# A change to a kernel

A Trainium2 kernel in raw Bass. Each change is traced through the code before it is run; then its result is given, and at the end why.

## The inputs

From the reference program:

~~~python
kernel_name = 'mk_adaln_ffn_d1_seqx_r4_9f8172'
~~~

The reference program's inputs, by name, type and shape:

~~~text
x: float32 [64, 64, 1024]
itok_B_8_3872: int32 [64]
L0_cond_log_dt: float32 [64]
L0_cond_C: float32 [64, 64, 2]
L0_cond_log_A_real: float32 [64, 64]
L0_cond_A_imag: float32 [64, 64]
L0_cond_D: float32 [64]
L0_ffn_A: float32 [64, 16, 1024]
L0_ffn_B: float32 [64, 1024, 16]
L0_ffn_Wr: float32 [64, 1024]
~~~

## The kernel

This version passes the check below. Parts that the changes do not touch are left out, as marked.

~~~python
from contextlib import ExitStack
import concourse.bass as bass
from concourse import mybir
P = 128
B, H, L = 64, 64, 1024
N = 64
E, R = 64, 16
D = L
ER = E * R
HT = P // B
TILES = H // HT
NC = L // P
NE = ER // P
EW = ER + E
HALF = 512
# ... lines 16 to 18 left out
FED = NC - 1
MIDDLE = 4
NS = FED * B
QUAD, PAIR = 32, 16
SWAP = [(i + PAIR) % QUAD for i in range(QUAD)]
# ... lines 24 to 26 left out
NEG = -3.0e38
F32 = mybir.dt.float32
F32R = mybir.dt.float32r
I32 = mybir.dt.int32
BF16 = mybir.dt.bfloat16
ALU = mybir.AluOpType
ACT = mybir.ActivationFunctionType
ROUND = 12582912.0
LOG2E = 1.4426950408889634
LN2_HI, LN2_LO = 0.693359375, -2.12194440e-4
INV_2PI = 0.15915494309189535
TWO_PI_1, TWO_PI_2, TWO_PI_3 = 6.28125, 0.0019350051879882812, 3.0199159819e-07
TWO_PI, PI = 6.2831850, 3.1415925
def build(nc, xt, x, length, parameters, a_t, b_t, wr_t, out):
    def rows(array, t, i):
        return bass.AP(array.tensor, t * (HT * L) + i * L, [[H * L, B], [1, L]])
    def shifted_rows(i, source=None, first=0, count=P):
# ... lines 44 to 52 stand in the diff
        def sb(name, shape, dt=F32, where=ctx):
            return where.enter_context(nc.sbuf_tensor(name, shape, dt))
        def ps(name, shape):
            return ctx.enter_context(nc.psum_tensor(name, shape, F32))
        def sem(name):
            return ctx.enter_context(nc.semaphore(name))
        def in_place(name, shape):
            with ExitStack() as loaded:
                arrived = sb(name + "_in", shape, where=loaded)
            return arrived, sb(name + "_lo", shape, F32R)
        a_hi = sb("a_hi", [P, NC, EW], F32R)
        a_in, a_lo = in_place("a", [P, NC, EW])
        b_in, b_lo = in_place("b", [P, NE, D])
        xt_in, xt_lo = in_place("xt", [P, HT, NC * B])
        t_hi, t_lo = sb("t_hi", [P, HT, P], F32R), sb("t_lo", [P, HT, P], F32R)
        args, turned = sb("args", [P, HT, 2, W]), sb("turned", [P, HT, 2, W])
        decay = sb("decay", [P, HT, W])
# ... lines 70 to 74 left out
        z = sb("z", [P, FED, HT, B])
        swapped, part = sb("swapped", [P, HT, B]), sb("part", [P, HT, B])
        y_m = sb("y_m", [P, NC, P])
        y_hi, y_lo = sb("y_hi", [P, NC, P], F32R), sb("y_lo", [P, NC, P], F32R)
# ... lines 79 to 81 left out
        mask = sb("mask", [P, NC, B], BF16)
# ... lines 83 to 96 left out
        with ExitStack() as early:
# ... lines 98 to 100 left out
            len_i, len_f = scratch("len_i", [P, B], I32), scratch("len_f", [P, B])
            pos_i, pos_f = scratch("pos_i", [P, NC], I32), scratch("pos_f", [P, NC])
# ... lines 103 to 112 left out
        logs, aim, cc = par[:, 0:2, :], par[:, 2, :], par[:, 3:5, :]
        z_hi, z_lo = sb("z_hi", [P, FED, HT, B], F32R), sb("z_lo", [P, FED, HT, B], F32R)
        xt_hi = sb("xt_hi", [P, HT, NC * B], F32R)
        square_sb = sb("square_sb", [P, ER])
        square_in = sb("square_in", [P, HT * P])
        row_in = sb("row_in", [P, HT, P], F32R)
        imaginary = sb("imaginary", [P, 1])
        real_only = sb("real_only", [P, 1])
        conv_ps = [ps(f"conv_ps{i}", [P, NC * B]) for i in range(HT)]
        h_ps = ps("h_ps", [P, 2, HALF])
        turn_ps = ps("turn_ps", [P, 2, HALF])
        out_ps = ps("out_ps", [P, 2, HALF])
        H_PARTS = [(turn_ps[:, 0, 0:EW - 768], 768, EW - 768, ER - 768),
                   (h_ps[:, 1, 0:384], 384, 384, 384), (h_ps[:, 0, 0:384], 0, 384, 384)]
        scores = turn_ps[:, 0, ER - 768:EW - 768]
        in_ps = h_ps[:, 0, 0:HT * P].rearrange("p (h s) -> p h s", h=HT)
        k_ps = h_ps[:, 1, 0:HT * P].rearrange("p (h s) -> p h s", h=HT)
        in_ps_1 = out_ps[:, 0, 0:HT * P].rearrange("p (h s) -> p h s", h=HT)
        k_ps_1 = out_ps[:, 1, 0:HT * P].rearrange("p (h s) -> p h s", h=HT)
        conv_0 = [out_ps[:, n, :].rearrange("p (h c b) -> p h c b", h=HT, b=B) for n in range(2)]
        x_last = xt_in[:, :, :].rearrange("p h n -> p (h n)")
        ENDS = [(out_ps[:, 0, :], slice(0, HALF)), (out_ps[:, 1, 0:HALF // 2], slice(HALF, HALF + HALF // 2)),
                (h_ps[:, 0, 0:HALF // 2], slice(HALF + HALF // 2, D))]
        HALVES = [(out_ps[:, half, :], slice(half * HALF, (half + 1) * HALF)) for half in range(2)]
        s_par, s_len, s_xt, s_x, s_out, s_t = (sem(n) for n in ("s_par", "s_len", "s_xt", "s_x", "s_out", "s_t"))
        s_w = [sem(f"s_w{i}") for i in range(1 + NC + NE)]
        s_iota, s_ident, s_calc, s_zeroed = sem("s_iota"), sem("s_ident"), sem("s_calc"), sem("s_zeroed")
        s_minus, s_rest_ps, s_blo, s_conv0, s_ym0 = (sem(n) for n in ("s_minus", "s_rest_ps", "s_blo", "s_conv0", "s_ym0"))
        s_mask, s_rates, s_tanh, s_turns, s_sins, s_far, s_farwave = (
            sem(n) for n in ("s_mask", "s_rates", "s_tanh", "s_turns", "s_sins", "s_far", "s_farwave"))
        s_whi, s_wlo = sem("s_whi"), sem("s_wlo")
        s_theta, s_whole, s_args, s_sine, s_decay, s_powers, s_other, s_raw = (
            sem(n) for n in ("s_theta", "s_whole", "s_args", "s_sine", "s_decay", "s_powers", "s_other", "s_raw"))
        s_rhi, s_rswap, s_row, s_ones, s_ohi, s_olo, s_turned, s_inhi, s_inlo, s_kps, s_kcopy, s_kdone = (
            sem(n) for n in ("s_rhi", "s_rswap", "s_row", "s_ones", "s_ohi", "s_olo", "s_turned", "s_inhi", "s_inlo", "s_kps", "s_kcopy", "s_kdone"))
        s_thi, s_tlo, s_xhi, s_xlo, s_near = (sem(n) for n in ("s_thi", "s_tlo", "s_xhi", "s_xlo", "s_near"))
        s_fed, s_first, s_swap, s_part, s_state, s_zhi, s_zlo = (
            sem(n) for n in ("s_fed", "s_first", "s_swap", "s_part", "s_state", "s_zhi", "s_zlo"))
# ... lines 151 to 157 stand in the diff
        loads = [(wr_t, a_in[:, :, ER:EW], a_hi[:, :, ER:EW], a_lo[:, :, ER:EW])]
        loads += [(a_t[:, c, :], a_in[:, c, 0:ER], a_hi[:, c, 0:ER], a_lo[:, c, 0:ER]) for c in range(NC)]
        FIRST_B = len(loads)
        loads += [(b_t[:, c, :], b_in[:, c, :], b_hi[:, c, :], b_lo[:, c, :]) for c in range(NE)]
        EARLY = [FIRST_B + c for c in (4, 5)]
        MIDST = [FIRST_B + c for c in (6, 7, 3, 2, 1, 0)]
        LATE = list(range(FIRST_B))
        REST_PS = [turn_ps, h_ps]
        HIGH = EARLY + MIDST + LATE
        LAGGED = EXACT + 1
        LOOP, END = LAGGED + 1, TILES - 3
        JM = P // QUAD
        TURNED = LAGGED + 3
        ROWED = LAGGED + 2
        block = ctx.enter_context(nc.Block())
        @block.sync
        def _(sp):
            def load_weights(i):
                source, arrived, _, _ = loads[i]
                sp.dma_start(arrived, source).then_inc(s_w[i], 16)
            def load_x(t):
                sp.dma_start(xt_in[:, :, :], xt[bass.ds(t, 1), :, :].rearrange("t p n -> (t p) n")).then_inc(s_xt, 16)
            def fetch_rows(t):
                for i in range(HT):
                    sp.dma_start(x_in[i * B:(i + 1) * B, :], rows(x, t, i)).then_inc(s_x, 16)
            def load_near(t):
                sp.wait_ge(s_kdone, t + 1)
                for i in range(HT):
                    sp.dma_start(t_lo[:, i, :].bitcast(F32), shifted_rows(i)).then_inc(s_t, 16)
            for quad in range(P // QUAD):
                first = quad * QUAD
                sp.dma_start(par[first:first + PAIR, :, :], parameters[quad * PAIR:(quad + 1) * PAIR, :, :]).then_inc(s_par, 16)
            sp.dma_start(xt_in[:, :, :], xt[0, :, :]).then_inc(s_xt, 16)
            for i in EARLY:
                load_weights(i)
# ... lines 193 to 200 stand in the diff
            load_x(1)
            for i in MIDST[2:]:
                load_weights(i)
            fetch_rows(0)
            load_near(1)
            sp.wait_ge(s_near, 2)
            load_x(2)
            def next_x(t):
                sp.wait_ge(s_near, t)
                load_x(t)
            def store_rows(t):
                sp.wait_ge(s_o, 2 * t + 2)
                for i in range(HT):
                    sp.dma_start(rows(out, t, i), x_in[i * B:(i + 1) * B, :]).then_inc(s_out, 16)
            def next_rows(t):
                sp.wait_ge(s_out, HT * 16 * t)
                fetch_rows(t)
            def send_powers(t):
                sp.wait_ge(s_insquares, t + 1 - TURNED)
                sp.dma_start(moved_in, square_in[:, :]).then_inc(s_inaway, 16)
            def bring_powers(t):
                sp.wait_ge(s_inaway, 16 * (t + 1 - TURNED))
                for jm in range(JM):
                    source = bass.AP(moved_in.tensor, jm * (HT * P // JM), [[HT * P, QUAD], [QUAD * HT * P, JM], [1, HT * P // JM]])
                    sp.dma_start(square_in[jm * QUAD:(jm + 1) * QUAD, :].rearrange("r (q f) -> r q f", q=JM), source).then_inc(s_inback, 16)
            def move_squares(t):
                sp.wait_ge(s_squares, t + 1 - LAGGED)
                sp.dma_start(moved, square_sb[:, :]).then_inc(s_away, 16)
                sp.wait_ge(s_away, 16 * (t + 1 - LAGGED))
                for jm in range(JM):
                    source = bass.AP(moved.tensor, jm * (ER // JM), [[ER, QUAD], [QUAD * ER, JM], [1, ER // JM]])
                    sp.dma_start(square_sb[jm * QUAD:(jm + 1) * QUAD, :].rearrange("r (q f) -> r q f", q=JM), source).then_inc(s_back, 16)
# ... lines 233 to 256 left out
            with sp.Fori(LOOP, END) as t:
# ... lines 258 to 260 left out
            sp.wait_ge(s_near, TILES)
            for i in range(HT):
                sp.dma_start(x_last[i * B:(i + 1) * B, :], rows(x, TILES - 1, i)).then_inc(s_xlast, 16)
            step(TILES - 1, prep=False, conv=False, table=False)
            for n, (_, columns) in enumerate(ENDS):
                sp.wait_ge(s_o, 2 * (TILES - 1) + n + 1)
                sp.dma_start(rows(out, TILES - 1, 0)[:, columns], x_last[0:B, columns]).then_inc(s_out, 16)
            sp.wait_ge(s_out, 16 * HT * (TILES - 1 + len(ENDS)))
        @block.gpsimd
        def _(pool):
            pool.iota(row_i[:, :], pattern=[[0, 1]], base=0, channel_multiplier=1).then_inc(s_iota, 1)
            pool.iota(grid_i[:, :], pattern=[[1, W]], base=0, channel_multiplier=0).then_inc(s_iota, 1)
            pool.iota(pos_i[:, :], pattern=[[P, NC]], base=0, channel_multiplier=1).then_inc(s_iota, 1)
# ... lines 274 to 282 left out
        @block.scalar
        def _(act):
# ... lines 285 to 288 left out
            def low_weights(n):
                act.wait_ge(s_rest_ps, n + 1)
                _, _, _, lo = loads[EARLY[n]]
                for half in range(2):
                    act.activation(lo[:, half * HALF:(half + 1) * HALF], REST_PS[n][:, half, :], ACT.Copy).then_inc(s_blo, 1)
# ... lines 294 to 308 left out
            def high_out(t):
                act.wait_ge(s_raw, HT * t + HT)
                act.wait_ge(s_conv, HT * t)
                act.activation(o_hi[:, :, :], out_raw[:, :, :], ACT.Copy).then_inc(s_ohi, 1)
                if isinstance(t, int) and t < ROWED:
                    return
                if not (isinstance(t, int) and t == ROWED):
                    act.wait_ge(s_kps, t)
                act.activation(row_in[:, :, :], out_raw[:, :, 0:P], ACT.Copy, scale=real_only[:, :]).then_inc(s_rhi, 1)
            def high_moved_in(t):
                act.wait_ge(s_inback, JM * 16 * (t + 1 - TURNED))
                act.wait_ge(s_fed, HT * t)
                act.activation(in_hi[:, :, :].rearrange("p h (q x) -> p h q x", q=JM),
                               square_in[:, :].rearrange("p (q h x) -> p h q x", q=JM, h=HT), ACT.Copy).then_inc(s_inhi, 1)
            def high_in(t):
                act.wait_ge(s_turned, t + 1)
                act.activation(in_hi[:, :, :], in_ps, ACT.Copy).then_inc(s_inhi, 1)
            def whole_in(t, source):
                act.wait_ge(s_turned, t + 1)
                act.activation(in_whole[:, :, :], source, ACT.Copy).then_inc(s_inhi, 1)
            def copy_k(t, source=k_ps):
                act.wait_ge(s_kps, t + 1)
# ... lines 331 to 337 stand in the diff
            def high_near(t):
                act.wait_ge(s_t, HT * 16 * t)
                act.activation(t_hi[:, :, :], t_lo[:, :, :].bitcast(F32), ACT.Copy).then_inc(s_thi, 1)
            def high_z(t):
                act.wait_ge(s_state, HT * (FED - 1) * (t + 1))
                act.activation(z_hi[:, :, :, :], z[:, :, :, :], ACT.Copy).then_inc(s_zhi, 1)
            def high_x(t):
                act.wait_ge(s_xt, 16 * t + 16)
                act.wait_ge(s_near, t)
                act.activation(xt_hi[:, :, :], xt_in[:, :, :], ACT.Copy).then_inc(s_xhi, 1)
            def high_y(t, i):
                act.wait_ge(s_ym, HT * t + i + 1)
                act.activation(y_hi[:, :, i * B:(i + 1) * B], y_m[:, :, i * B:(i + 1) * B], ACT.Copy).then_inc(s_yhi, 1)
            for quad in range(P // QUAD):
                first = quad * QUAD + PAIR
                act.dma_start(par[first:first + PAIR, :, :], parameters[quad * PAIR:(quad + 1) * PAIR, :, :]).then_inc(s_par, 16)
            act.wait_ge(s_rates, 1)
            act.activation(tanh_half[:, :], rates[:, :], ACT.Tanh, scale=0.5).then_inc(s_tanh, 1)
            decays(0)
            act.activation(far_decay[:, :], rates[:, :], ACT.Exp, scale=float(P)).then_inc(s_farwave, 1)
            act.wait_ge(s_turns, 1)
            act.activation(sin_half[:, :], turns[:, :], ACT.Sin, scale=PI).then_inc(s_sins, 1)
            act.activation(sin_full[:, :], turns[:, :], ACT.Sin, scale=TWO_PI).then_inc(s_sins, 1)
            theta(0)
            act.dma_start(len_i[:, :], length.partition_broadcast(P)).then_inc(s_len, 16)
            split_weights(EARLY[0])
            sines(0)
            split_weights(EARLY[1])
            whole_in(0, in_ps)
            copy_k(0)
# ... lines 368 to 375 stand in the diff
            for i in MIDST[:2]:
                split_weights(i)
            sines(1)
            decays(1)
            theta(2)
            for i in MIDST[2:5]:
                split_weights(i)
            def exps(t):
                act.wait_ge(s_negmax, t + 1)
                act.activation(exp_all[:, :], score_sb[:, :], ACT.Exp, bias=neg_max[:, :]).then_inc(s_exp, 1)
                act.wait_ge(s_rest, t + 1)
                act.activation(exp_rest[:, :], rest_b[:, :], ACT.Exp, bias=neg_max[:, :]).then_inc(s_exp, 1)
            def high_turned(t, n, turned_before, hi):
                bank = 1 - n
                act.wait_ge(s_turn, turned_before + n + 1)
                act.activation(hi[:, 4 * bank:4 * bank + 4, :].rearrange("p c n -> p (c n)"), turn_ps[:, bank, :],
                               ACT.Copy).then_inc(s_ghi, 1)
            def high_squares(t):
                act.wait_ge(s_back, JM * 16 * (t + 1 - LAGGED))
                act.wait_ge(s_down, 2 * t)
                act.activation(g_hi[:, :, :].rearrange("p c (q x) -> p c q x", q=JM),
                               square_sb[:, :].rearrange("p (q c x) -> p c q x", q=JM, c=NE), ACT.Copy).then_inc(s_ghi, 2)
# ... lines 398 to 490 left out
            for n, (_, columns) in enumerate(ENDS):
                act.wait_ge(s_o, 2 * (TILES - 1) + n + 1)
                act.dma_start(rows(out, TILES - 1, 1)[:, columns], x_last[B:HT * B, columns]).then_inc(s_out, 16)
        @block.vector
        def _(dve):
            calc = [0]
            def link(ins):
                calc[0] += 1
                ins.then_inc(s_calc, 1)
                dve.wait_ge(s_calc, calc[0])
# ... lines 501 to 506 left out
            def pair(make, *previous):
                done = []
                for i in range(2):
                    for last in previous:
                        after(last[i])
                    done.append(mark(make(i)))
                return done
# ... lines 514 to 520 left out
            def make_powers(t):
# ... lines 522 to 527 left out
                dve.tensor_tensor(out=powers[:, :, :, :], in0=turned[:, :, :, :],
                                  in1=decay[:, :, :].unsqueeze(2).to_broadcast([P, HT, 2, W]), op=ALU.mult).then_inc(s_powers, 1)
            def out_factors(t):
# ... lines 531 to 533 left out
                if isinstance(t, int) and 0 < t <= EXACT:
                    dve.wait_ge(s_conv, HT * t)
# ... lines 536 to 546 left out
            def low_row(t):
                if isinstance(t, int) and t == ROWED:
                    dve.wait_ge(s_kps, ROWED)
                    dve.tensor_scalar(real[:, :], phase_own[:, :].to_broadcast([P, P]), 0.0, 1.0, ALU.mult, ALU.add).then_inc(s_ones, 1)
# ... lines 551 to 557 left out
            def turn_powers(t):
# ... lines 559 to 561 left out
                dve.transpose(out=square_in[:, :].rearrange("p (m h x) -> p m h x", m=JM, h=HT),
                              in_=powers[:, :, 0, 0:P].rearrange("p h (m x) -> p m h x", m=JM)).then_inc(s_insquares, 1)
            def low_moved_in(t):
                dve.wait_ge(s_inhi, t + 1)
                dve.tensor_tensor(out=in_lo[:, :, :].rearrange("p h (q x) -> p h q x", q=JM),
                                  in0=square_in[:, :].rearrange("p (q h x) -> p h q x", q=JM, h=HT),
                                  in1=in_hi[:, :, :].rearrange("p h (q x) -> p h q x", q=JM).bitcast(F32),
# ... lines 569 to 571 left out
                dve.tensor_tensor(out=in_lo[:, :, :], in0=in_ps, in1=in_hi[:, :, :].bitcast(F32), op=ALU.subtract).then_inc(s_inlo, 1)
            def add_skip(t):
                dve.wait_ge(s_kcopy, t + 1)
                at_zero = k_sb[:, :, PAD]
                dve.tensor_tensor(out=at_zero, in0=at_zero, in1=skip[:, bass.ds(HT * t, HT)], op=ALU.add).then_inc(s_kdone, 1)
            def low_near(t):
                dve.wait_ge(s_thi, t + 1 - EXACT)
                dve.tensor_tensor(out=t_lo[:, :, :], in0=t_lo[:, :, :].bitcast(F32), in1=t_hi[:, :, :].bitcast(F32),
                                  op=ALU.subtract).then_inc(s_tlo, 1)
            def low_x(t):
                dve.wait_ge(s_xhi, t + 1 - EXACT)
                dve.tensor_tensor(out=xt_lo[:, :, :], in0=xt_in[:, :, :], in1=xt_hi[:, :, :].bitcast(F32),
                                  op=ALU.subtract).then_inc(s_xlo, 1)
            def first_states(t):
                if isinstance(t, int) and 0 < t <= EXACT:
                    dve.wait_ge(s_conv, HT * t)
                for i in range(HT):
# ... lines 589 to 595 stand in the diff
                        if c > 1 and i == 0:
                            dve.wait_ge(s_state, moves * n + HT * (c - 1))
# ... lines 598 to 603 stand in the diff
                            dve.wait_ge(s_swap, moves * t + c)
                        dve.scalar_tensor_tensor(out=z[:, c, i, :], in0=swapped[:, i, :], scalar=step_other[:, bass.ds(n + i, 1)],
                                                 in1=part[:, i, :], op0=ALU.mult, op1=ALU.add).then_inc(s_state, 1)
            def low_z(t):
                dve.wait_ge(s_zhi, t + 1 - EXACT)
                dve.tensor_tensor(out=z_lo[:, :, :, :], in0=z[:, :, :, :], in1=z_hi[:, :, :, :].bitcast(F32), op=ALU.subtract).then_inc(s_zlo, 1)
            def mask_y(t, i):
# ... lines 611 to 622 stand in the diff
                dve.tensor_tensor(out=y_lo[:, :, head], in0=y_m[:, :, head], in1=y_hi[:, :, head].bitcast(F32),
                                  op=ALU.subtract).then_inc(s_ylo, 1)
            def low_up(n):
                _, c0, width, _ = H_PARTS[n]
                columns = slice(c0, c0 + width)
                dve.wait_ge(s_whi, len(HIGH))
                dve.wait_ge(s_up, 3 + n + 1)
                dve.tensor_tensor(out=a_lo[:, :, columns], in0=a_in[:, :, columns], in1=a_hi[:, :, columns].bitcast(F32),
                                  op=ALU.subtract).then_inc(s_wlo, 1)
            def low_weights(i):
                dve.wait_ge(s_whi, HIGH.index(i) + 1)
                _, arrived, hi, lo = loads[i]
                dve.tensor_tensor(out=lo, in0=arrived, in1=hi.bitcast(F32), op=ALU.subtract).then_inc(s_wlo, 1)
            powers_tmp = turned[:, :, :, :]
            low_swapped = turned[:, :, 0, 0:P]
            dve.wait_ge(s_iota, 3)
            dve.tensor_copy(pos_f[:, :], pos_i[:, :])
            dve.tensor_copy(grid[:, :], grid_i[:, :])
            link(dve.tensor_scalar(odd_i[:, :], row_i[:, :], 4, 1, ALU.logical_shift_right, ALU.bitwise_and))
            link(dve.tensor_copy(odd[:, :], odd_i[:, :]))
            dve.tensor_scalar(sign[:, :], odd[:, :], -2.0, 1.0, ALU.mult, ALU.add)
            dve.tensor_scalar(phase_own[:, :], odd[:, :], -0.25, 0.25, ALU.mult, ALU.add)
            link(dve.tensor_scalar(phase_other[:, :], odd[:, :], 0.25, None, ALU.mult))
            dve.tensor_scalar(real[:, :], phase_own[:, :].to_broadcast([P, P]), 4.0, None, ALU.mult)
# ... lines 647 to 732 left out
            products_re = mark(dve.scalar_tensor_tensor(out=re_re, in0=fr[:, :], scalar=sign[:, :], in1=er[:, :], op0=ALU.mult, op1=ALU.mult))
            products_im = mark(dve.tensor_tensor(out=im_re, in0=fi[:, :], in1=er[:, :], op=ALU.mult))
            after(products_re)
            dve.tensor_tensor(out=alpha[:, :], in0=re_re, in1=im_im, op=ALU.subtract)
            after(products_im)
            weight = mark(dve.tensor_tensor(out=beta[:, :], in0=re_im, in1=im_re, op=ALU.subtract))
            arguments(0)
            make_powers(0)
            after(weight)
            out_factors(0)
            link(dve.tensor_scalar(far[:, 1, :], turns[:, :], float(P), None, ALU.mult))
            dve.tensor_scalar(whole[:, 1, :], far[:, 1, :], ROUND, ROUND, ALU.add, ALU.subtract)
            link(dve.tensor_scalar(far[:, 0, :], far[:, 1, :], 0.25, None, ALU.add))
            link(dve.tensor_scalar(whole[:, 0, :], far[:, 0, :], ROUND, ROUND, ALU.add, ALU.subtract))
            dve.tensor_tensor(out=far_turn[:, :, :], in0=far[:, :, :], in1=whole[:, :, :], op=ALU.subtract).then_inc(s_far, 1)
            add_skip(0)
            dve.wait_ge(s_farwave, 2)
# ... lines 750 to 767 stand in the diff
            out_factors(1)
            for i in MIDST[2:4]:
                low_weights(i)
            def gate(t):
                dve.wait_ge(s_up, 3 * t + 1)
                dve.tensor_copy(score_sb[:, :], scores).then_inc(s_router, 1)
                dve.max(out=top_a[:, :], in_=scores).then_inc(s_router, 1)
                dve.wait_ge(s_router, 6 * t + 2)
                dve.tensor_scalar(neg_max[:, :], top_a[:, 0:1], -1.0, None, ALU.mult).then_inc(s_negmax, 1)
                dve.match_replace(out=rest_a[:, :], in_to_replace=top_a[:, :], in_values=score_sb[:, :], imm_value=NEG).then_inc(s_router, 1)
                dve.wait_ge(s_router, 6 * t + 3)
                dve.sem_inc(s_passed, 1)
                dve.max(out=top_b[:, :], in_=rest_a[:, :]).then_inc(s_router, 1)
                dve.wait_ge(s_router, 6 * t + 4)
                dve.sem_inc(s_passed, 1)
                dve.match_replace(out=rest_b[:, :], in_to_replace=top_b[:, :], in_values=rest_a[:, :], imm_value=NEG).then_inc(s_rest, 1)
# ... lines 784 to 790 left out
            def gate_part(t, n):
# ... lines 792 to 795 left out
                dve.tensor_tensor(out=hg[:, c0:c0 + width].rearrange("p (e r) -> p e r", r=R),
                                  in0=psum[:, 0:width].rearrange("p (e r) -> p e r", r=R),
                                  in1=gates[:, k0:k1].unsqueeze(2).to_broadcast([P, k1 - k0, R]), op=ALU.mult).then_inc(s_hg, 1)
            def low_gated(t, n, hi=g_hi, lo=g_lo):
                bank = 1 - n
                dve.wait_ge(s_ghi, 2 * t + n + 1)
                dve.tensor_tensor(out=lo[:, 4 * bank:4 * bank + 4, :].rearrange("p c n -> p (c n)"), in0=turn_ps[:, bank, :],
                                  in1=hi[:, 4 * bank:4 * bank + 4, :].rearrange("p c n -> p (c n)").bitcast(F32),
                                  op=ALU.subtract).then_inc(s_glo, 1)
            def turn_squares(t):
                dve.wait_ge(s_hg, 3 * t + 3)
                dve.transpose(out=square_sb[:, :].rearrange("p (m c x) -> p m c x", m=JM, c=NE),
                              in_=hg[:, :].rearrange("p (c m x) -> p m c x", c=NE, m=JM)).then_inc(s_squares, 1)
            def low_squares(t):
                dve.wait_ge(s_ghi, 2 * t + 2)
                dve.tensor_tensor(out=g_lo[:, :, :].rearrange("p c (q x) -> p c q x", q=JM),
                                  in0=square_sb[:, :].rearrange("p (q c x) -> p c q x", q=JM, c=NE),
                                  in1=g_hi[:, :, :].rearrange("p c (q x) -> p c q x", q=JM).bitcast(F32),
# ... lines 814 to 819 left out
            def add_rows(t, n):
                psum, columns = HALVES[n]
# ... lines 822 to 824 left out
                dve.scalar_tensor_tensor(out=x_in[:, columns], in0=psum, scalar=gate_scale[:, :],
                                         in1=x_in[:, columns], op0=ALU.mult, op1=ALU.add).then_inc(s_o, 1)
            def add_last(t, n):
                psum, columns = ENDS[n]
# ... lines 829 to 831 left out
                dve.scalar_tensor_tensor(out=x_last[:, columns], in0=psum, scalar=gate_scale[:, :],
                                         in1=x_last[:, columns], op0=ALU.mult, op1=ALU.add).then_inc(s_o, 1)
            def first_step():
# ... lines 835 to 841 left out
                states(1, range(1, 2))
# ... lines 843 to 846 left out
                states(1, range(2, 4))
                low_gated(0, 1)
                states(1, range(4, FED))
# ... lines 850 to 862 left out
            def second_step():
                first_states(2)
                states(2, range(1, MIDDLE))
                gate(1)
                states(2, range(MIDDLE, FED))
# ... lines 868 to 892 left out
            def third_step():
                first_states(3)
                states(3, range(1, MIDDLE))
                gate(2)
                arguments(4)
                states(3, range(MIDDLE, FED))
# ... lines 899 to 920 left out
            def step(t, conv=True, prep=True, table=True):
                second = isinstance(t, int) and t == LAGGED
                if conv:
                    first_states(t + 1)
                    states(t + 1, range(1, MIDDLE))
# ... lines 926 to 928 left out
                if conv:
                    states(t + 1, range(MIDDLE, FED))
# ... lines 931 to 997 left out
        @block.tensor
        def _(pe):
            def whole_b(n):
                _, arrived, hi, _ = loads[EARLY[n]]
                pe.wait_ge(s_whi, n + 1)
                for half in range(2):
                    columns = slice(half * HALF, (half + 1) * HALF)
                    pe.matmul(REST_PS[n][:, half, :], ident[:, :], arrived[:, columns], start=True, stop=False)
                    last = pe.matmul(REST_PS[n][:, half, :], minus[:, :], hi[:, columns], start=False, stop=True)
                last.then_inc(s_rest_ps, 1)
            def turn_in(t, target=in_ps):
                pe.wait_ge(s_powers, t + 1)
                for i in range(HT):
                    last = pe.transpose(target[:, i, :], powers[:, i, 0, 0:P], ident[:, :])
                last.then_inc(s_turned, 1)
# ... lines 1013 to 1022 left out
            def whole_row(t, target):
                pe.wait_ge(s_raw, HT * t + HT)
                pe.matmul(target, real[:, :].bitcast(F32), out_raw[:, :, 0:P], start=True, stop=True).then_inc(s_kps, 1)
            def feed(t):
                pe.wait_ge(s_inlo, t + 1 - EXACT)
                pe.wait_ge(s_xlo, t + 1 - EXACT)
                pe.wait_ge(s_ym, HT * t)
# ... lines 1030 to 1034 left out
            def whole_feed(t, heads=range(HT)):
                pe.wait_ge(s_inhi, t + 1)
                pe.wait_ge(s_xt, 16 * t + 16)
                if t:
                    pe.wait_ge(s_part, HT * (FED - 1) * t)
                for i in heads:
                    pe.matmul(conv_ps[i][:, 0:NS], in_whole[:, i, :], xt_in[:, i, 0:NS], start=True, stop=True).then_inc(s_fed, 1)
            def near(t):
                pe.wait_ge(s_tlo, t + 1 - EXACT)
                pe.wait_ge(s_part, HT * (FED - 1) * (t + 1))
                for i in range(HT):
                    pe.matmul(conv_ps[i][:, :], t_hi[:, i, :], xt_hi[:, i, :], start=True, stop=False)
                    pe.matmul(conv_ps[i][:, :], t_hi[:, i, :], xt_lo[:, i, :], start=False, stop=False)
                    last = pe.matmul(conv_ps[i][:, :], t_lo[:, i, :], xt_hi[:, i, :], start=False, stop=False)
                last.then_inc(s_near, 1)
            def from_states(t):
                pe.wait_ge(s_zlo, t + 1 - EXACT)
                for i in range(HT):
                    later = conv_ps[i][:, B:NC * B].rearrange("p (c b) -> p c b", b=B)
# ... lines 1054 to 1065 stand in the diff
                for i in range(HT):
                    later = conv_0[n][:, i, first - n * (NC // 2):, :]
                    pe.matmul(later, out_raw[:, i, 1:P + 1], z[:, first - 1:end - 1, i, :], start=False, stop=i == HT - 1,
                              skip_group_check=True).then_inc(s_conv0 if n == 0 else s_conv, 1)
            def whole_conv(t):
                pe.wait_ge(s_t, HT * 16 * t)
                pe.wait_ge(s_part, HT * (FED - 1) * (t + 1))
                for i in range(HT):
                    last = pe.matmul(conv_ps[i][:, :], t_lo[:, i, :].bitcast(F32), xt_in[:, i, :], start=True, stop=False)
                last.then_inc(s_near, 1)
                pe.wait_ge(s_state, HT * (FED - 1) * (t + 1))
                for i in range(HT):
                    later = conv_ps[i][:, B:NC * B].rearrange("p (c b) -> p c b", b=B)
                    pe.matmul(later, out_raw[:, i, 1:P + 1], z[:, :, i, :], start=False, stop=True).then_inc(s_conv, 1)
            def product_high(o, hi, w_hi, w_lo, columns, order, first=False):
                for c in order:
                    for moving in (w_hi, w_lo):
                        pe.matmul(o, hi[:, c, :], moving[:, c, columns], start=first and c == order[0] and moving is w_hi, stop=False)
            def product_low(o, lo, w_hi, columns, order):
                for c in order:
                    last = pe.matmul(o, lo[:, c, :], w_hi[:, c, columns], start=False, stop=c == order[-1])
                return last
            def whole_product(n, c):
                o, c0, width, _ = H_PARTS[n]
                return pe.matmul(o, y_m[:, c, :], a_in[:, c, c0:c0 + width], start=c == 0, stop=c == NC - 1)
            def up(t, conv, first=False):
                for n, (o, c0, width, _) in enumerate(H_PARTS):
                    if first:
                        pe.wait_ge(s_wlo, len(MIDST) + n + 1)
                    if n == 1 and conv:
                        pe.wait_ge(s_kcopy, t + 2)
                    product_high(o, y_hi, a_hi, a_lo, slice(c0, c0 + width), range(NC), first=True)
                    if n == 0:
                        pe.wait_ge(s_ylo, HT * (t - EXACT) + HT)
                    product_low(o, y_lo, a_hi, slice(c0, c0 + width), range(NC)).then_inc(s_up, 1)
            def turn_hg(blocks):
                for c in blocks:
                    last = pe.transpose(turn_ps[:, c // 4, (c % 4) * P:(c % 4 + 1) * P], hg[:, c * P:(c + 1) * P], ident[:, :])
                return last
            def down_high(half, order, first=False):
                product_high(out_ps[:, half, :], g_hi, b_hi, b_lo, slice(half * HALF, (half + 1) * HALF), order, first)
            def down_low(half):
                product_low(out_ps[:, half, :], g_lo, b_hi, slice(half * HALF, (half + 1) * HALF), (4, 5, 6, 7, 0, 1, 2, 3)).then_inc(s_down, 1)
# ... lines 1109 to 1117 stand in the diff
                        whole_product(n, c)
                pe.wait_ge(s_ym, HT)
                for n in range(len(H_PARTS)):
                    for c in range(NC // 2, NC):
                        if n == 2 and c == NC - 2:
                            pe.wait_ge(s_hg, 2)
                            turn_hg((7, 6, 5, 4)).then_inc(s_turn, 1)
                        pe.wait_ge(s_w[1 + c], 16)
                        last = whole_product(n, c)
                    last.then_inc(s_up, 1)
                    if n == 0:
                        turn_in(1, in_ps_1)
                    if n == 1:
                        whole_feed(1)
                        whole_row(1, k_ps_1)
                pe.wait_ge(s_ghi, 1)
                pe.wait_ge(s_kcopy, 2)
                pe.wait_ge(s_wlo, 2)
                down_high(0, (4, 5, 6, 7), first=True)
                pe.wait_ge(s_hg, 3)
                turn_hg((3, 2, 1, 0)).then_inc(s_turn, 1)
                down_high(1, (4, 5, 6, 7), first=True)
# ... lines 1140 to 1150 left out
            def second_step():
                pe.wait_ge(s_glo, 2)
                pe.wait_ge(s_ym, 2 * HT)
                pe.wait_ge(s_kcopy, 3)
                for n in range(len(H_PARTS)):
                    for c in range(NC):
                        last = whole_product(n, c)
                    last.then_inc(s_up, 1)
# ... lines 1159 to 1167 left out
                for half in range(2):
                    down_high(half, (4, 5, 6, 7), first=True)
# ... lines 1170 to 1177 left out
            def down(t, half):
# ... lines 1179 to 1181 left out
                down_high(half, range(NE), first=True)
# ... lines 1183 to 1185 left out
            def third_step():
                pe.wait_ge(s_glo, 4)
                pe.wait_ge(s_yhi, HT)
                up(2, True, first=True)
# ... lines 1190 to 1223 left out
                if prep:
                    feed(t + 2)
            def last_down(t):
                pe.wait_ge(s_glo, 2 * t + 2)
                for n, (o, columns) in enumerate(ENDS):
                    if n < 2:
                        pe.wait_ge(s_o, 2 * (t - 1) + n + 1)
                    product_high(o, y_hi, b_hi, b_lo, columns, range(NE), first=True)
                    product_low(o, y_lo, b_hi, columns, range(NE)).then_inc(s_down, 1)
            pe.wait_ge(s_ident, 2)
            pe.wait_ge(s_minus, 3)
            pe.wait_ge(s_rates, 1)
            for n in range(14):
                pe.matmul(turn_ps[:, 0, 0:P], ident[:, :], ident[:, :], start=True, stop=True)
            whole_b(0)
            turn_in(0)
            whole_row(0, k_ps)
# ... lines 1241 to 1250 stand in the diff
            step(LAGGED)
            with pe.Fori(LOOP, END) as t:
                step(t)
            step(TILES - 3)
            step(TILES - 2, prep=False)
            step(TILES - 1, conv=False, prep=False)
            last_down(TILES - 1)
def kernel(x, itok_B_8_3872, L0_cond_log_dt, L0_cond_C, L0_cond_log_A_real, L0_cond_A_imag, L0_cond_D,
           L0_ffn_A, L0_ffn_B, L0_ffn_Wr):
    import numpy as np
    import concourse.bacc as bacc
    from concourse.bass_utils import run_bass_kernel_spmd
    x = np.ascontiguousarray(x)
    xt = x.reshape(B, TILES, HT, NC, P)[..., ::-1].transpose(1, 4, 2, 3, 0).reshape(TILES, P, HT * NC * B)
    c = np.asarray(L0_cond_C)
    parameters = np.empty((2, N, 6, H), x.dtype)
    parameters[:, :, 0] = np.asarray(L0_cond_log_dt)
# ... lines 1268 to 1273 left out
    arrays = {
# ... lines 1275 to 1278 left out
        "a_t": np.asarray(L0_ffn_A).reshape(ER, NC, P).transpose(2, 1, 0),
        "b_t": np.asarray(L0_ffn_B).transpose(0, 2, 1).reshape(NE, P, D).transpose(1, 0, 2),
        "wr_t": np.asarray(L0_ffn_Wr).reshape(E, NC, P).transpose(2, 1, 0),
# ... lines 1282 to 1286 left out
    out = nc.dram_tensor("out", (B, H, L), F32, kind="ExternalOutput").ap()
# ... lines 1288 to 1290 left out
~~~

## The check

Each version is built for the chip and then run in the instruction-level simulator with its race detector on. The run must end, and the outputs must be finite and agree with the reference within bounds. A version can fail by a data race, a semaphore race, a deadlock, NaN or inf, wrong values, a read of memory that it has not written, or a refusal by the build. The simulator fills memory that was never written with NaN and refuses most reads of bytes that still belong to an earlier tile.

## Change 1, to the kernel above

~~~diff
--- before.py
+++ after.py
@@ -44,9 +44,9 @@
         source = i * B if source is None else source
         row = k_sb[source:source + 1, i, first:KROW]
         return bass.AP(row.tensor, row.offset, [[HT * KROW, 1], [1, count], [1, P]])
-    def first_rows(i):
+    def first_rows(i, quads):
         return [(t_lo[q * QUAD:(q + 1) * QUAD, i, :].bitcast(F32), shifted_rows(i, i * B + 2 * q * (QUAD // 8), q * QUAD, QUAD))
-                for q in range(P // QUAD)]
+                for q in quads]
     moved = nc.dram_tensor("moved", (P, ER), F32, kind="Internal").ap()
     moved_in = nc.dram_tensor("moved_in", (P, HT * P), F32, kind="Internal").ap()
     with ExitStack() as ctx:
@@ -151,7 +151,8 @@
         s_conv, s_ym, s_yhi, s_ylo = sem("s_conv"), sem("s_ym"), sem("s_yhi"), sem("s_ylo")
         s_router, s_negmax, s_rest, s_exp, s_passed, s_scale = (
             sem(n) for n in ("s_router", "s_negmax", "s_rest", "s_exp", "s_passed", "s_scale"))
-        s_t0 = sem("s_t0")
+        s_t0 = [sem(f"s_t0_{i}") for i in range(HT)]
+        s_near0 = sem("s_near0")
         s_insquares, s_inaway, s_inback = sem("s_insquares"), sem("s_inaway"), sem("s_inback")
         s_squares, s_away, s_back, s_xlast = sem("s_squares"), sem("s_away"), sem("s_back"), sem("s_xlast")
         s_up, s_hg, s_turn, s_ghi, s_glo, s_down, s_o = (sem(n) for n in ("s_up", "s_hg", "s_turn", "s_ghi", "s_glo", "s_down", "s_o"))
@@ -193,8 +194,9 @@
             for i in LATE[:6]:
                 load_weights(i)
             sp.wait_ge(s_kdone, 1)
-            for block, source in first_rows(0):
-                sp.dma_start(block, source).then_inc(s_t0, 16)
+            for i in range(HT):
+                for block, source in first_rows(i, range(0, JM // 2)):
+                    sp.dma_start(block, source).then_inc(s_t0[i], 16)
             for i in MIDST[:2] + LATE[6:]:
                 load_weights(i)
             sp.wait_ge(s_near, 1)
@@ -331,7 +333,8 @@
                 if isinstance(t, int) and t == 0:
                     act.wait_ge(s_zeroed, 1)
                 elif isinstance(t, int) and t == 1:
-                    act.wait_ge(s_t0, HT * JM * 16)
+                    for i in range(HT):
+                        act.wait_ge(s_t0[i], JM * 16)
                 else:
                     act.wait_ge(s_t, HT * 16 * (t - 1))
                 act.activation(k_sb[:, :, PAD:PAD + P], source, ACT.Copy).then_inc(s_kcopy, 1)
@@ -368,8 +371,9 @@
             act.wait_ge(s_far, 1)
             act.activation(far_sin[:, :, :], far_turn[:, :, :], ACT.Sin, scale=TWO_PI).then_inc(s_farwave, 1)
             act.wait_ge(s_kdone, 1)
-            for block, source in first_rows(1):
-                act.dma_start(block, source).then_inc(s_t0, 16)
+            for i in range(HT):
+                for block, source in first_rows(i, range(JM // 2, JM)):
+                    act.dma_start(block, source).then_inc(s_t0[i], 16)
             low_weights(0)
             theta(1)
             low_weights(1)
@@ -589,7 +593,11 @@
                     dve.wait_ge(s_fed, HT * t + i + 1)
                     dve.tensor_copy(z[:, 0, i, :], conv_ps[i][:, 0:B]).then_inc(s_first, 1)
                 dve.wait_ge(s_first, HT * t + HT)
-            def states(t, chunks):
+            def mask_of(first, end):
+                dve.wait_ge(s_mask, 1)
+                dve.tensor_tensor(out=mask[:, first:end, :], in0=pos_f[:, first:end].unsqueeze(2).to_broadcast([P, end - first, B]),
+                                  in1=len_f[:, :].unsqueeze(1).to_broadcast([P, end - first, B]), op=ALU.is_lt).then_inc(s_mask, 1)
+            def states(t, chunks, amid=None):
                 n, moves = HT * t, FED - 1
                 for c in chunks:
                     for i in range(HT):
@@ -598,6 +606,8 @@
                         dve.scalar_tensor_tensor(out=part[:, i, :], in0=z[:, c - 1, i, :], scalar=step_own[:, bass.ds(n + i, 1)],
                                                  in1=conv_ps[i][:, c * B:(c + 1) * B], op0=ALU.mult, op1=ALU.add).then_inc(s_part, 1)
                     dve.stream_shuffle(swapped[:, :, :], z[:, c - 1, :, :], SWAP).then_inc(s_swap, 1)
+                    if amid:
+                        amid()
                     dve.wait_ge(s_part, moves * n + HT * c)
                     for i in range(HT):
                         if i == 0:
@@ -611,12 +621,13 @@
                 dve.wait_ge(s_conv, HT * t + i + 1)
                 dve.tensor_tensor(out=y_m[:, :, i * B:(i + 1) * B], in0=conv_ps[i][:, :].rearrange("p (c b) -> p c b", b=B),
                                   in1=mask[:, :, :], op=ALU.mult).then_inc(s_ym, 1)
-            def mask_first(n):
-                chunks = slice(n * (NC // 2), (n + 1) * (NC // 2))
-                dve.wait_ge(s_conv0 if n == 0 else s_conv, HT)
-                for i in range(HT):
-                    dve.tensor_tensor(out=y_m[:, chunks, i * B:(i + 1) * B], in0=conv_0[n][:, i, :, :],
-                                             in1=mask[:, chunks, :], op=ALU.mult).then_inc(s_ym0 if n == 0 else s_ym, 1)
+            def mask_chunks(first, end, done):
+                n = first // (NC // 2)
+                chunks = slice(first, end)
+                held = slice(first - n * (NC // 2), end - n * (NC // 2))
+                for i in range(HT):
+                    dve.tensor_tensor(out=y_m[:, chunks, i * B:(i + 1) * B], in0=conv_0[n][:, i, held, :],
+                                      in1=mask[:, chunks, :], op=ALU.mult).then_inc(done, 1)
             def low_y(t, i):
                 head = slice(i * B, (i + 1) * B)
                 dve.wait_ge(s_yhi, HT * (t - EXACT) + i + 1)
@@ -750,18 +761,22 @@
             link(dve.tensor_tensor(out=er[:, :], in0=far_sin[:, 1, :], in1=far_decay[:, :], op=ALU.mult))
             dve.tensor_tensor(out=step_own[:, :], in0=far_sin[:, 0, :], in1=far_decay[:, :], op=ALU.mult)
             link(dve.tensor_scalar(step_other[:, :], er[:, :], sign[:, :], -1.0, ALU.mult, ALU.mult))
+            dve.wait_ge(s_len, 16)
+            dve.tensor_copy(len_f[:, :], len_i[:, :]).then_inc(s_mask, 1)
             first_states(0)
-            states(0, range(1, 3))
-            dve.wait_ge(s_len, 16)
-            link(dve.tensor_copy(len_f[:, :], len_i[:, :]))
-            dve.tensor_tensor(out=mask[:, :, :], in0=pos_f[:, :].unsqueeze(2).to_broadcast([P, NC, B]),
-                              in1=len_f[:, :].unsqueeze(1).to_broadcast([P, NC, B]), op=ALU.is_lt).then_inc(s_mask, 1)
-            dve.wait_ge(s_mask, 1)
+            states(0, range(1, 2), lambda: mask_of(0, NC // 2))
+            states(0, range(2, 3), lambda: mask_of(NC // 2, NC))
+            dve.wait_ge(s_near0, 1)
+            dve.wait_ge(s_mask, 2)
+            mask_chunks(0, 1, s_ym0)
             states(0, range(3, 4))
-            mask_first(0)
+            dve.wait_ge(s_conv0, HT)
+            mask_chunks(1, NC // 2, s_ym0)
             states(0, range(4, FED))
             arguments(1)
-            mask_first(1)
+            dve.wait_ge(s_conv, HT)
+            dve.wait_ge(s_mask, 3)
+            mask_chunks(NC // 2, NC, s_ym)
             for i in MIDST[:2]:
                 low_weights(i)
             make_powers(1)
@@ -1054,12 +1069,10 @@
                     pe.matmul(later, o_hi[:, i, 1:P + 1], z_hi[:, :, i, :], start=False, stop=False)
                     pe.matmul(later, o_hi[:, i, 1:P + 1], z_lo[:, :, i, :], start=False, stop=False)
                     pe.matmul(later, o_lo[:, i, 1:P + 1], z_hi[:, :, i, :], start=False, stop=True).then_inc(s_conv, 1)
-            def whole_near_0(n):
+            def whole_near_0(n, i):
                 columns = slice(n * HALF // 2, (n + 1) * HALF // 2)
-                for i in range(HT):
-                    last = pe.matmul(conv_0[n][:, i, :, :], t_lo[:, i, :].bitcast(F32), xt_in[:, i, columns],
-                                     start=i == 0, stop=False, skip_group_check=True)
-                return last
+                return pe.matmul(conv_0[n][:, i, :, :], t_lo[:, i, :].bitcast(F32), xt_in[:, i, columns],
+                                 start=i == 0, stop=False, skip_group_check=True)
             def whole_from_states_0(n):
                 first, end = (1, NC // 2) if n == 0 else (NC // 2, NC)
                 pe.wait_ge(s_state, HT * (end - 2))
@@ -1109,9 +1122,10 @@
             def first_step():
                 pe.wait_ge(s_w[0], 16)
                 pe.wait_ge(s_blo, 2 * len(EARLY))
-                pe.wait_ge(s_ym0, HT)
                 for c in range(NC // 2):
-                    if c == 2:
+                    if c < 2:
+                        pe.wait_ge(s_ym0, HT * c + HT)
+                    if c == 3:
                         whole_from_states_0(1)
                     pe.wait_ge(s_w[1 + c], 16)
                     for n in range(len(H_PARTS)):
@@ -1241,10 +1255,13 @@
             whole_feed(0)
             pe.wait_ge(s_kcopy, 1)
             whole_b(1)
-            pe.wait_ge(s_t0, HT * JM * 16)
-            whole_near_0(0)
+            pe.wait_ge(s_t0[0], JM * 16)
+            whole_near_0(0, 0)
+            whole_near_0(1, 0)
+            pe.wait_ge(s_t0[1], JM * 16)
+            whole_near_0(0, 1).then_inc(s_near0, 1)
             whole_from_states_0(0)
-            whole_near_0(1).then_inc(s_near, 1)
+            whole_near_0(1, 1).then_inc(s_near, 1)
             first_step()
             second_step()
             third_step()
~~~

### Trace

1. Hunks in order.
- `first_rows(i, quads)`: selects which quads of `t_lo[:, i, :]` are listed.
- `s_t0` becomes two semaphores; `s_near0` is new.
- SP: quads 0–1 of both heads, on `s_t0[i]`.
- `copy_k(1)`: waits 64 on each `s_t0[i]`.
- ACT: quads 2–3 of both heads.
- `mask_of` and the `amid` hook: `mask`, `s_mask`.
- `mask_chunks` replaces `mask_first`: reads `conv_0[n]` (`out_ps` bank n), writes `y_m`.
- DVE start-up: reordered, and chunk 0 is masked early.
- `whole_near_0(n, i)`: one matmul per call.
- `first_step`: waits per chunk; `whole_from_states_0(1)` moves from c = 2 to c = 3.
- PE start-up: near matmuls are ordered by head, with an increment of `s_near0`.

2. DMA counts. JM = 128 // 32 = 4. SP gives `range(0, 2)` and ACT `range(2, 4)`, for i = 0 and 1. Each `s_t0[i]` therefore gets 2 + 2 DMAs of 16, which is 64. The waits `pe.wait_ge(s_t0[0], JM * 16)` and its pair ask for 64, the full total. The Trainium skill's DMA page warns that with several DMAs on one semaphore an intermediate value does not show which one landed. Only the total is waited for here, so a head is complete when its wait passes. Together the quads cover partitions 0–127 of `t_lo[:, i, :]`.

3. Could `copy_k(1)` overwrite `k_sb` while a DMA still reads it? It waits 64 on both semaphores, covering all sixteen reads' former role: eight blocks, two heads by four quads, 128 counts in all. Nothing is left in flight.

4. Mask values. The copy `dve.tensor_copy(len_f[:, :], len_i[:, :]).then_inc(s_mask, 1)` makes 1. `mask_of(0, 4)` waits 1 and makes 2; `mask_of(4, 8)` waits 1 and makes 3. The removed `link` on `len_f` is replaced by the wait for 1 inside `mask_of`. Chunks 0–3 are read after `dve.wait_ge(s_mask, 2)`, and 4–7 after `dve.wait_ge(s_mask, 3)`. All increments come from the DVE, whose queue is FIFO, so 2 means that the first half is written. `pos_f` was written before several linked operations. `amid` runs once in each of the two calls, since `range(1, 2)` and `range(2, 3)` have one trip.

5. Does the earlier `dve.wait_ge(s_len, 16)` block anything that the length DMA needs? ACT issues `act.dma_start(len_i...)` after `theta(0)`, ahead of `whole_in(0, in_ps)`, so it does not need `first_states(0)`. No cycle shows.

6. PSUM accumulation at the start. `conv_0[0]` is all 512 columns of `out_ps` bank 0: head 0 in columns 0–255, head 1 in 256–511, with 64 columns a chunk. `whole_near_0(0, 0)` has `start=True` and clears the bank's bits. `whole_near_0(1, 0)` does so for bank 1. `whole_near_0(0, 1)` and `whole_near_0(1, 1)` have `start=False` on columns with clear bits, so they overwrite. `whole_from_states_0(0)` adds on chunks 1–3 in bank 0, where both heads have been written. In bank 1, `whole_near_0(1, 1)` comes before `whole_from_states_0(1)`. The arithmetic is sound.

7. Is chunk 0 final when it is read? `whole_near_0(0, 1).then_inc(s_near0, 1)` is the last PE write to chunk 0 of either head: `whole_from_states_0(0)` has first = 1 and covers chunks 1–3. Matmuls complete in program order, so `s_near0` at 1 also covers head 0. The values of chunk 0 are right.

8. What does PE do in bank 0 during that read? After `whole_near_0(0, 1)` PE goes to `whole_from_states_0(0)`, whose only wait is `pe.wait_ge(s_state, HT * (end - 2))`, here 2 * (4 - 2) = 4. `states(0, range(1, 2))` brings `s_state` to 2 and `states(0, range(2, 3))` brings it to 4. Both precede `mask_chunks(0, 1, s_ym0)` on the DVE queue. So the last `scalar_tensor_tensor` of c = 2 releases PE into two matmuls on `out_ps` bank 0, columns 64–255 and 320–511, all 128 partitions. At about the same time DVE passes `s_near0` and `s_mask` and runs two `tensor_tensor` reads of columns 0–63 and 256–319 of the same bank and partitions.

9. Does any line order the two? PE would need a wait on `s_ym0` ahead of `whole_from_states_0(0)`; the first is `pe.wait_ge(s_ym0, HT * c + HT)` in `first_step`, after it. DVE would need `s_conv0`; `dve.wait_ge(s_conv0, HT)` comes only after `states(0, range(3, 4))`, behind the chunk 0 read. The old `mask_first(0)` waited `s_conv0` at HT before any read of bank 0, and that wait no longer covers chunk 0. Nothing orders them.

10. Do disjoint columns save it? The Trainium skill's PSUM page states that a TensorE write and a VectorE read of one bank and 32-partition quadrant at the same time collide, at disjoint columns too, and that the guard must go by bank and quadrant rather than address. Both accesses span all four quadrants of bank 0. If `t_lo` arrives late the overlap still stands, since `s_near0` then releases DVE just as PE moves on.

11. Other reads. `mask_chunks(1, NC // 2, s_ym0)` follows `s_conv0` at 2, and PE's next work is `whole_near_0(1, 1)` in bank 1. `mask_chunks(NC // 2, NC, s_ym)` follows `s_conv` at 2; `turn_in(1, in_ps_1)` into bank 0 comes after `pe.wait_ge(s_ym, HT)`. Both keep one engine per bank.

12. `first_step` counts. `s_ym0` gets 2 from chunk 0 and 4 overall after chunks 1–3; the waits are 2 at c = 0 and 4 at c = 1. At c = 3, `whole_from_states_0(1)` waits `s_state` 2 * 6 = 12, which DVE reaches in `states(0, range(4, FED))` without needing PE's later work. It increments `s_conv` twice, which DVE's final wait takes. No deadlock follows.

13. Weighing. Values, semaphore totals and progress hold. The one fault is the unordered pair on `out_ps` bank 0: DVE's early read of chunk 0 against PE's `whole_from_states_0(0)`. The doubt is whether the detector counts disjoint columns of one bank as a conflict. The expected first failure is a PSUM bank conflict there.

Verdict before the run: it fails with a data race (chance of passing: 27 in 100).

### Result

The version failed with a data race.

~~~text
PsumBankConflict: PSUM bank conflict (core 0): DVE READ(out_ps) and the earlier PE WRITE(out_ps) both use PSUM bank 6, partitions 0-31, and nothing orders them: the earlier instruction is PE instruction #32 and engine DVE is only synchronized with PE instructions through #30.
Prior Instruction I-2048 :  PE Matmult out=[dt.float32@out_ps_set+320:[[1024, 128], [1, 192]]] in=[dt.float32@z_set+64:[[896, 128], [128, 3], [1, 64]], dt.float32@out_raw_set+131:[[260, 128], [1, 128]]] start_tensor_calc=False stop_tensor_calc=True tile_size=(128, 128) tile_position=(0, 0)  update:S[s_conv0]++1
Current Instruction I-901 : DVE TensorTensor wait:S[s_mask]>=2 out=[dt.float32@y_m_set:[[1024, 128], [1, 64]]] in=[dt.float32@out_ps_set:[[1024, 128], [1, 64]], dt.bfloat16@mask_set:[[512, 128], [1, 64]]] op=AluOpType.mult  update:S[s_ym0]++1
~~~

## Trying a fix

Steps 8 to 10 found it. Bank 6 is `out_ps` bank 0. PE #32, output at +320, is head 1 of `whole_from_states_0(0)`; DVE I-901 reads head 0, chunk 0, and knows PE only through #30, the `s_near0` matmul. PE must wait for both chunk 0 reads, which keeps them early.

~~~diff
--- before.py
+++ after.py
@@ -1261,4 +1261,5 @@
             pe.wait_ge(s_t0[1], JM * 16)
             whole_near_0(0, 1).then_inc(s_near0, 1)
+            pe.wait_ge(s_ym0, HT)
             whole_from_states_0(0)
             whole_near_0(1, 1).then_inc(s_near, 1)
~~~

`s_ym0` reaches 2 only when both chunk 0 reads are done, so bank 0 is then free for PE. The new risk is a cycle, but DVE needs only `s_near0`, `s_mask` and states 1 and 2, all supplied before PE's wait. The next increments of `s_ym0` follow `s_conv0`, hence this wait, and the total of 4 stays. The remaining doubt is a second fault behind the first, perhaps in left-out lines. Chance of passing: 88 in 100.

The patched version passed the check.

The pass confirms the wait as a cure: PE may write `out_ps` bank 0 again only after both chunk 0 reads; the patched version was not run on a chip. "PE must wait" is too strong: a DVE wait for `s_conv0` also orders the pair, but later. Given up is PE's overlap with those reads, for `whole_near_0(1, 1)` too, though it writes bank 1 and could stand ahead of the wait, untested.

## Why change 1 failed

The rule comes from the Trainium skill's PSUM page: two engines on one PSUM bank and 32-partition quadrant must be ordered, whichever columns they touch. In the passing kernel `mask_first(0)` waited for `s_conv0` at HT before any read of the bank.

The fault could show on a chip too: the page reports `PSUM_COLLISION` and wrong read data for this pair at disjoint columns when they overlap. This kernel on a chip: not run.

The trace in hindsight. The forecast was right. Steps 8 to 10 decided it.

Step 3 is false in "all sixteen reads' former role": the code issues eight DMAs, two heads by four quads, whose 8 * 16 = 128 counts are 64 on each `s_t0[i]`. Its conclusion holds.

The result settles the doubt in step 13: the detector goes by bank and partitions, so disjoint columns conflict. Step 5's "No cycle shows" holds on printed lines: `dve.wait_ge(s_farwave, 2)` stands before the new `s_len` wait, and ACT makes that second count with `far_sin`, after it has issued the length DMA. The trace named no second fault, and none showed in the patched version.

To carry over. When a read of part of a PSUM bank is moved ahead of the wait for the bank's later matmuls, check that every access by another engine to that bank and quadrant, here the TensorE writes, is ordered with the read, even one to other columns; final values in the columns read are not enough.
